# Folding the low half of the 64-row final hidden block into the spare partitions of the down projection's high operand, with the matching weight load, split and matmul changes

A Trainium2 kernel in raw Bass, reviewed for correctness before it was run.

## The reference

~~~python
import numpy as np
import jax
import jax.numpy as jnp
def _softmax(x, axis=-1):
    return jax.nn.softmax(x, axis=axis)
def _gelu(x):
    return jax.nn.gelu(x, approximate=True)
def _silu(x):
    return jax.nn.silu(x)
def _sigmoid(x):
    return jax.nn.sigmoid(x)
def _layernorm(x, axis=-1, eps=1e-05):
    m = jnp.mean(x, axis=axis, keepdims=True)
    v = jnp.var(x, axis=axis, keepdims=True)
    return (x - m) / jnp.sqrt(v + eps)
def _scatter_add(tgt, idx, src, axis=0):
    return tgt.at[idx].add(src)
def _segment_sum(src, seg, n):
    return jax.ops.segment_sum(src, seg, n)
kernel_name = 'mk_decoder_preln_d1_seqx_r8_6490e1'
def setup_inputs(seed: int=0):
    np.random.seed(seed)
    _w = jnp.asarray
    def _rec_inputs():
        import jax
        import jax.numpy as jnp
        _rk = jax.random.key(seed)
        x = 7.22e-05 + 1 * jax.random.normal(jax.random.fold_in(_rk, 1), (16, 128, 256), jnp.float32)
        _lenS = 128 - jax.random.randint(jax.random.fold_in(_rk, 7), (16,), 0, max(1, 128 // 4) + 1, jnp.int32)
        _lenS2 = 128 - jax.random.randint(jax.random.fold_in(_rk, 8), (16,), 0, max(1, 128 // 4) + 1, jnp.int32)
        _ctx_512P = jax.random.normal(jax.random.fold_in(_rk, 11), (16, 16, 64), jnp.float32)
        _ctx_512c = jax.random.dirichlet(jax.random.fold_in(_rk, 511), 0.3 * jnp.ones((16,), jnp.float32), (16, 128))
        _ctx_512t = jnp.einsum('bsk,bkd->bsd', _ctx_512c, _ctx_512P)
        _ctx_512t = _ctx_512t * jax.lax.rsqrt(jnp.mean(jnp.square(_ctx_512t)) + 1e-12) * 0.953939
        ctx_512 = -0.000514642 + 1.00011 * (_ctx_512t + 0.3 * jax.random.normal(jax.random.fold_in(_rk, 611), (16, 128, 64), jnp.float32))
        return (x, ctx_512)
    x, ctx_512 = _rec_inputs()
    def _L0_attn_setup():
        import jax, jax.numpy as jnp
        import numpy as np
        B, T, C, H = (4, 256, 256, 32)
        N = C // H
        N_LAYER, LAYER_ID = (24, 12)
        EPS = 1e-05 * 64
        key = jax.random.key(seed)
        ks = jax.random.split(key, 8)
        r01 = LAYER_ID / (N_LAYER - 1)
        r10 = 1.0 - LAYER_ID / N_LAYER
        ddd = np.arange(C, dtype=np.float64) / C
        maa_k = (1.0 - ddd ** r10).astype(np.float32)
        maa_v = (1.0 - (ddd ** r10 + 0.3 * r01)).astype(np.float32)
        maa_r = (1.0 - ddd ** (0.5 * r10)).astype(np.float32)
        maa_g = maa_r.copy()
        h = np.arange(H, dtype=np.float64)
        time_decay = (-6.0 + 5.0 * (h / (H - 1)) ** (0.7 + 1.3 * r01)).astype(np.float32)
        time_faaaa = (r01 * (1.0 - h / (H - 1))).astype(np.float32)
        s = C ** (-0.5)
        lin = lambda k: jax.random.normal(k, (C, C), jnp.float32) * s
        z = jnp.zeros((C,), jnp.float32)
        return dict(x=jax.random.normal(ks[0], (B, T, C), jnp.float32), Wr=lin(ks[1]), br=z, Wk=lin(ks[2]), bk=z, Wv=lin(ks[3]), bv=z, Wg=lin(ks[4]), bg=z, Wo=lin(ks[5]), bo=z, ln_g=jnp.ones((C,), jnp.float32), ln_b=z, maa_k=jnp.asarray(maa_k), maa_v=jnp.asarray(maa_v), maa_r=jnp.asarray(maa_r), maa_g=jnp.asarray(maa_g), time_decay=jnp.asarray(time_decay), time_faaaa=jnp.asarray(time_faaaa))
    _L0_attn_all = _L0_attn_setup()
    _L0_attn_in = {k: v for k, v in _L0_attn_all.items() if k in ('Wr', 'br', 'Wk', 'bk', 'Wv', 'bv', 'Wg', 'bg', 'Wo', 'bo', 'ln_g', 'ln_b', 'maa_k', 'maa_v', 'maa_r', 'maa_g', 'time_decay', 'time_faaaa')}
    del _L0_attn_all
    def _L0_xattn_setup():
        import jax, jax.numpy as jnp
        import numpy as np
        B, S, H, NH, L = (2, 256, 256, 16, 64)
        HD = H // NH
        key = jax.random.key(seed)
        k1, k2, k3, k4, k5 = jax.random.split(key, 5)
        scale = 0.02
        return {'q': jax.random.normal(k1, (B, S, H), dtype=jnp.float32), 'latent_kv': jax.random.normal(k2, (B, S, L), dtype=jnp.float32), 'Wq': jax.random.normal(k3, (H, H), dtype=jnp.float32) * scale, 'Wkv_expand': jax.random.normal(k4, (2 * H, L), dtype=jnp.float32) * scale, 'Wout': jax.random.normal(k5, (H, H), dtype=jnp.float32) * scale}
    _L0_xattn_all = _L0_xattn_setup()
    _L0_xattn_in = {k: v for k, v in _L0_xattn_all.items() if k in ('Wq', 'Wkv_expand', 'Wout')}
    del _L0_xattn_all
    def _L0_ffn_setup():
        import jax, jax.numpy as jnp
        import numpy as np
        E = 8
        TOP_K = 2
        H = 256
        I = 176
        SI = 704
        key = jax.random.key(seed)
        ks = jax.random.split(key, 9)
        s = lambda fan_in: 1.0 / np.sqrt(fan_in)
        return {'hidden_states': jax.random.normal(ks[0], (4, 256, H), dtype=jnp.float32), 'router_w': jax.random.normal(ks[1], (E, H), dtype=jnp.float32) * s(H), 'w_gate': jax.random.normal(ks[2], (E, H, I), dtype=jnp.float32) * s(H), 'w_up': jax.random.normal(ks[3], (E, H, I), dtype=jnp.float32) * s(H), 'w_down': jax.random.normal(ks[4], (E, I, H), dtype=jnp.float32) * s(I), 'sw_gate': jax.random.normal(ks[5], (H, SI), dtype=jnp.float32) * s(H), 'sw_up': jax.random.normal(ks[6], (H, SI), dtype=jnp.float32) * s(H), 'sw_down': jax.random.normal(ks[7], (SI, H), dtype=jnp.float32) * s(SI), 'shared_gate_w': jax.random.normal(ks[8], (H,), dtype=jnp.float32) * s(H)}
    _L0_ffn_all = _L0_ffn_setup()
    _L0_ffn_in = {k: v for k, v in _L0_ffn_all.items() if k in ('router_w', 'w_gate', 'w_up', 'w_down', 'sw_gate', 'sw_up', 'sw_down', 'shared_gate_w')}
    del _L0_ffn_all
    return {'x': x, 'ctx_512': ctx_512, 'L0_attn_Wr': _L0_attn_in['Wr'], 'L0_attn_br': _L0_attn_in['br'], 'L0_attn_Wk': _L0_attn_in['Wk'], 'L0_attn_bk': _L0_attn_in['bk'], 'L0_attn_Wv': _L0_attn_in['Wv'], 'L0_attn_bv': _L0_attn_in['bv'], 'L0_attn_Wg': _L0_attn_in['Wg'], 'L0_attn_bg': _L0_attn_in['bg'], 'L0_attn_Wo': _L0_attn_in['Wo'], 'L0_attn_bo': _L0_attn_in['bo'], 'L0_attn_ln_g': _L0_attn_in['ln_g'], 'L0_attn_ln_b': _L0_attn_in['ln_b'], 'L0_attn_maa_k': _L0_attn_in['maa_k'], 'L0_attn_maa_v': _L0_attn_in['maa_v'], 'L0_attn_maa_r': _L0_attn_in['maa_r'], 'L0_attn_maa_g': _L0_attn_in['maa_g'], 'L0_attn_time_decay': _L0_attn_in['time_decay'], 'L0_attn_time_faaaa': _L0_attn_in['time_faaaa'], 'L0_xattn_Wq': _L0_xattn_in['Wq'], 'L0_xattn_Wkv_expand': _L0_xattn_in['Wkv_expand'], 'L0_xattn_Wout': _L0_xattn_in['Wout'], 'L0_ffn_router_w': _L0_ffn_in['router_w'], 'L0_ffn_w_gate': _L0_ffn_in['w_gate'], 'L0_ffn_w_up': _L0_ffn_in['w_up'], 'L0_ffn_w_down': _L0_ffn_in['w_down'], 'L0_ffn_sw_gate': _L0_ffn_in['sw_gate'], 'L0_ffn_sw_up': _L0_ffn_in['sw_up'], 'L0_ffn_sw_down': _L0_ffn_in['sw_down'], 'L0_ffn_shared_gate_w': _L0_ffn_in['shared_gate_w']}
def reference(x, ctx_512, L0_attn_Wr, L0_attn_br, L0_attn_Wk, L0_attn_bk, L0_attn_Wv, L0_attn_bv, L0_attn_Wg, L0_attn_bg, L0_attn_Wo, L0_attn_bo, L0_attn_ln_g, L0_attn_ln_b, L0_attn_maa_k, L0_attn_maa_v, L0_attn_maa_r, L0_attn_maa_g, L0_attn_time_decay, L0_attn_time_faaaa, L0_xattn_Wq, L0_xattn_Wkv_expand, L0_xattn_Wout, L0_ffn_router_w, L0_ffn_w_gate, L0_ffn_w_up, L0_ffn_w_down, L0_ffn_sw_gate, L0_ffn_sw_up, L0_ffn_sw_down, L0_ffn_shared_gate_w):
    import jax
    import jax.numpy as jnp
    def _L0_attn_ref(x, Wr, br, Wk, bk, Wv, bv, Wg, bg, Wo, bo, ln_g, ln_b, maa_k, maa_v, maa_r, maa_g, time_decay, time_faaaa):
        import jax, jax.numpy as jnp
        import numpy as np
        B, T, C, H = (4, 256, 256, 32)
        N = C // H
        N_LAYER, LAYER_ID = (24, 12)
        EPS = 1e-05 * 64
        Bx, Tx, Cx = x.shape
        Q = 32 if Tx % 32 == 0 else 128 if Tx % 128 == 0 else Tx
        nc = Tx // Q
        xx = jnp.pad(x, ((0, 0), (1, 0), (0, 0)))[:, :Tx] - x
        xk = x + xx * maa_k
        xv = x + xx * maa_v
        xr = x + xx * maa_r
        xg = x + xx * maa_g
        r = (xr @ Wr.T + br).reshape(Bx, Tx, H, N).transpose(0, 2, 1, 3)
        k = (xk @ Wk.T + bk).reshape(Bx, Tx, H, N).transpose(0, 2, 3, 1)
        v = (xv @ Wv.T + bv).reshape(Bx, Tx, H, N).transpose(0, 2, 1, 3)
        g = jax.nn.silu(xg @ Wg.T + bg)
        w = jnp.exp(-jnp.exp(time_decay))
        u = time_faaaa
        t = jnp.arange(Q)
        ws = (w ** Q)[None, :, None, None]
        wkv = (w[:, None] ** (Q - 1 - t))[None, :, None, :]
        wb = (w[:, None] ** t)[None, :, :, None]
        diff = t[:, None] - t[None, :]
        pw = w[:, None, None] ** jnp.maximum(diff - 1, 0)
        Wm = jnp.where(diff > 0, pw, jnp.where(diff == 0, u[:, None, None], 0.0))
        r_c = r.reshape(Bx, H, nc, Q, N).transpose(2, 0, 1, 3, 4)
        k_c = k.reshape(Bx, H, N, nc, Q).transpose(3, 0, 1, 2, 4)
        v_c = v.reshape(Bx, H, nc, Q, N).transpose(2, 0, 1, 3, 4)
        def step(state, chunk):
            rr, kk, vv = chunk
            att = rr @ kk * Wm
            y = att @ vv + rr @ state * wb
            state = ws * state + kk * wkv @ vv
            return (state, y)
        state0 = jnp.zeros((Bx, H, N, N), x.dtype)
        _, ys = jax.lax.scan(step, state0, (r_c, k_c, v_c))
        y = ys.transpose(1, 2, 0, 3, 4).reshape(Bx, H, Tx, N)
        y = y.transpose(0, 2, 1, 3).reshape(Bx, Tx, Cx)
        z = y.reshape(Bx * Tx, H, N)
        mu = z.mean(-1, keepdims=True)
        var = z.var(-1, keepdims=True)
        zn = ((z - mu) * jax.lax.rsqrt(var + EPS)).reshape(Bx, Tx, Cx)
        y = (zn * ln_g + ln_b) * g
        return y @ Wo.T + bo
    def _L0_xattn_ref(q, latent_kv, Wq, Wkv_expand, Wout):
        import jax, jax.numpy as jnp
        import numpy as np
        B, S, H, NH, L = (2, 256, 256, 16, 64)
        HD = H // NH
        b, sq, _ = q.shape
        sk = latent_kv.shape[1]
        qp = q @ Wq.T
        kv = latent_kv @ Wkv_expand.T
        k, v = jnp.split(kv, 2, axis=-1)
        qh = qp.reshape(b, sq, NH, HD).transpose(0, 2, 1, 3)
        kh = k.reshape(b, sk, NH, HD).transpose(0, 2, 1, 3)
        vh = v.reshape(b, sk, NH, HD).transpose(0, 2, 1, 3)
        inv_sqrt_d = 1.0 / jnp.sqrt(jnp.float32(HD))
        scores = jnp.einsum('bhqd,bhkd->bhqk', qh, kh) * inv_sqrt_d
        causal = jnp.tril(jnp.ones((sq, sk), dtype=bool))
        scores = jnp.where(causal, scores, jnp.finfo(scores.dtype).min)
        attn = jax.nn.softmax(scores, axis=-1)
        out = jnp.einsum('bhqk,bhkd->bhqd', attn, vh)
        out = out.transpose(0, 2, 1, 3).reshape(b, sq, H)
        return out @ Wout.T
    def _L0_ffn_ref(hidden_states, router_w, w_gate, w_up, w_down, sw_gate, sw_up, sw_down, shared_gate_w):
        import jax, jax.numpy as jnp
        import numpy as np
        E = 8
        TOP_K = 2
        H = 256
        I = 176
        SI = 704
        B, S, Hd = hidden_states.shape
        x = hidden_states.reshape(-1, Hd)
        shared = jnp.einsum('ts,sh->th', jax.nn.silu(x @ sw_gate) * (x @ sw_up), sw_down)
        logits = x @ router_w.T
        probs = jax.nn.softmax(logits.astype(jnp.float32), axis=-1)
        top_w, top_i = jax.lax.top_k(probs, TOP_K)
        top_w = top_w / jnp.sum(top_w, axis=-1, keepdims=True)
        combine = jnp.sum(jax.nn.one_hot(top_i, E, dtype=x.dtype) * top_w[..., None].astype(x.dtype), axis=1)
        h = jax.nn.silu(jnp.einsum('th,ehi->eti', x, w_gate)) * jnp.einsum('th,ehi->eti', x, w_up)
        expert_out = jnp.einsum('eti,eih->eth', h, w_down)
        routed = jnp.einsum('eth,te->th', expert_out, combine)
        shared_out = jax.nn.sigmoid(x @ shared_gate_w)[:, None] * shared
        return (routed + shared_out).reshape(B, S, Hd)
    x = x + _L0_attn_ref(_layernorm(x, axis=-1), L0_attn_Wr, L0_attn_br, L0_attn_Wk, L0_attn_bk, L0_attn_Wv, L0_attn_bv, L0_attn_Wg, L0_attn_bg, L0_attn_Wo, L0_attn_bo, L0_attn_ln_g, L0_attn_ln_b, L0_attn_maa_k, L0_attn_maa_v, L0_attn_maa_r, L0_attn_maa_g, L0_attn_time_decay, L0_attn_time_faaaa)
    x = x + _L0_xattn_ref(_layernorm(x, axis=-1), ctx_512, L0_xattn_Wq, L0_xattn_Wkv_expand, L0_xattn_Wout)
    x = x + _L0_ffn_ref(_layernorm(x, axis=-1), L0_ffn_router_w, L0_ffn_w_gate, L0_ffn_w_up, L0_ffn_w_down, L0_ffn_sw_gate, L0_ffn_sw_up, L0_ffn_sw_down, L0_ffn_shared_gate_w)
    return x
_drawn_inputs = setup_inputs
def setup_inputs(seed=0):
    import zlib
    import numpy as np
    out = dict(_drawn_inputs(seed))
    spreads = {'L0_attn_br': (0.0, 0.1),
     'L0_attn_bk': (0.0, 0.1),
     'L0_attn_bv': (0.0, 0.1),
     'L0_attn_bg': (0.0, 0.1),
     'L0_attn_bo': (0.0, 0.1),
     'L0_attn_ln_g': (1.0, 0.2),
     'L0_attn_ln_b': (0.0, 0.1)}
    factors = {'L0_xattn_Wq': 30.839}
    for name, (base, spread) in spreads.items():
        noise = np.random.default_rng([zlib.crc32(name.encode()), seed]).standard_normal(out[name].shape)
        drawn = base * np.exp(spread * noise) if base else spread * noise
        out[name] = jnp.asarray(drawn.astype(out[name].dtype))
    for name, factor in factors.items():
        out[name] = (out[name] * factor).astype(out[name].dtype)
    return out
~~~

## The kernel before

This version passed the check below.

Parts that the change does not touch are left out, as marked.

~~~python
from contextlib import ExitStack
import concourse.bass as bass
from concourse import mybir
F32 = mybir.dt.float32
F32R = mybir.dt.float32r
BF16 = mybir.dt.bfloat16
I32 = mybir.dt.int32
ALU = mybir.AluOpType
ACT = mybir.ActivationFunctionType
AX = mybir.AxisListType.X
P = 128
NEG = -1.0e30
def decoder_layer(nc, x, ctx_in, Wr, br, Wk, bk, Wv, bv, Wg, bg, Wo, bo, ln_g, ln_b,
                  maa_k, maa_v, maa_r, maa_g, time_decay, time_faaaa, Wq, Wkv, Wout,
                  router_w, w_gate, w_up, w_down, sw_gate, sw_up, sw_down, shared_gate_w, out):
    B, T, C = x.shape
    H = time_decay.shape[0]
    N = C // H
    L = ctx_in.shape[2]
    XH = 16
    XD = C // XH
    E, _, I = w_gate.shape
    SI = sw_gate.shape[1]
    KC = C // P
    GB = 4
    NG = B // GB
    GT = GB * T
    HT = GT // 2
    NR = E * I
    NF = NR + SI
    FB = -(-NF // P)
    FP = FB * P
    FN = 2 * FB
    TICKS = FN + 2
    LN_EPS = 1e-5
    GN_EPS = 1e-5 * 64
    assert T == P and KC == 2 and GT == 512 and N == 8 and XD == 16 and NF - (FB - 1) * P == 64
    es = ExitStack()
    with es:
        def sb(name, shape, dt):
            return es.enter_context(nc.sbuf_tensor(name, shape, dt))
# ... lines 42 to 45 left out
        def sem(name):
            return es.enter_context(nc.semaphore(name))
# ... lines 48 to 68 left out
        BR, BK, BG, LNG, LNB, MR, MK, MV, MG = range(9)
# ... lines 70 to 79 left out
        CWS = 3
# ... lines 81 to 90 left out
        A = sb("A", [P, 10240], F32)
# ... lines 92 to 97 left out
        XX = A[:, 2048:3072].rearrange("p (k b t) -> p k b t", k=KC, b=GB)
        vt = tokx
        gact = A[:, 3072:4096].rearrange("p (k n) -> p k n", k=KC)
        VW = 4 * N
# ... lines 102 to 110 left out
        QT = GT // 2
# ... lines 112 to 134 left out
        SWAP = list(range(XD, 2 * XD)) + list(range(XD))
# ... lines 136 to 138 left out
        S = sb("S", [P, 400], F32)
# ... lines 140 to 159 left out
        cwD = nc.dram_tensor("cw_rows", (NG, E + 1, GT), F32, kind="Internal").ap()
        PSB = es.enter_context(nc.psum_tensor("bank", [P, 8, 512], F32))
        PS = [PSB[:, i, :] for i in range(8)]
# ... lines 163 to 166 left out
        w_in = [sem(f"w_in{n}") for n in range(9)]
        f_in = [sem(f"f_in{n}") for n in range(8)]
        ident_made = sem("ident_made")
        consts = sem("consts")
# ... lines 171 to 185 left out
        f_hi = sem("f_hi")
        f_lo = [sem("f_lo_dve"), sem("f_lo_pool")]
        x_in = sem("x_in")
        xres_in = sem("xres_in")
# ... lines 190 to 273 left out
        R_EXP = 14
        R_STEPS = 20
        GN_STEPS = 13
        HEADVAR_MADE = 2 + 1 + 3
        CONSTS = HEADVAR_MADE + 1 + 3 * GB + 2 + 2 + E + 9 + 3
        block = es.enter_context(nc.Block())
        sq = [Wr, Wk, Wv, Wg, Wo, Wq, Wout]
        W_V, W_O, W_Q, W_OUT, W_KV, W_RT = 2, 4, 5, 6, 7, 8
# ... lines 282 to 285 left out
        W_BANK = [0, 1, 5, 6, 7, 0, 1, 6, 7]
        W_SINCE = {W_Q: 0, W_OUT: 1, W_KV: 3, W_RT: W_O}
        W_EARLY = 4
        SCORE_BANKS = [0, 1, 3, 2, 5, 6, 7]
# ... lines 290 to 292 left out
        RB = NR // P
        SB = SI // P
        NU = (FB - 1) * P
        FW = [(wGh, wGl, rawG, 0, FP), (wGh, wGl, rawG, 1, FP), (wUh, wUl, rawU, 0, NU), (wUh, wUl, rawU, 1, NU)]
        FD = [(0, 6), (6, RB), (RB, RB + SB)]
        NFW = len(FW) + len(FD) + 1
        def split_part(n, pool_side):
            hi, lo, raw, k, width = FW[n]
            w = slice(FCUT, width) if pool_side else slice(0, FCUT)
            return hi[:, k, w], lo[:, k, w], raw[:, k, w]
        FCUT = 2 * NF // 3
        def packed(n):
            return n % FB == FB - 1
        def hidden(n):
            return slice(0, P // 2) if packed(n) else slice(0, P)
        def up_part(bank, n):
            return bank[P // 2:P, 0:HT] if packed(n) else bank[:, HT:GT]
        def split_hi(n):
            if n < 4:
                hi, lo, raw, k, width = FW[n]
                return hi[:, k, 0:width], raw[:, k, 0:width]
            if n < 7:
                j0, j1 = FD[n - 4]
                return wDh[:, j0:j1, :], rawD[:, j0:j1, :]
            return wDh[0:64, FB - 1, :], rawD[0:64, FB - 1, :]
        def expert_rows(j):
            cuts = sorted({j * P, min((j + 1) * P, NF)} | {n * I for n in range(1, E + 1) if j * P < n * I < (j + 1) * P})
            return [(a - j * P, b - j * P, min(a // I, E)) for a, b in zip(cuts, cuts[1:])]
        def cw_bank(g):
            return 6 if g + 1 < NG else 1
        CW_DMAS = [len(expert_rows(n % FB)) for n in range(FN)]
        def cwb_landed(g, n):
            c = g * FN + n
            return 16 * sum(CW_DMAS[m % FN] for m in range(c % CWS, c + 1, CWS))
        LAST_C = (NG - 1) * FN
        AHEAD = 10
        SILU_AHEAD = 8
        LAST_BANKS = [5, 6, 2, 3, 4]
        LAST_HB, LAST_HT, LAST_CW = 12, 6, 8
        hb_last = A[:, R2:R2 + LAST_HB * HT].rearrange("p (s n) -> p s n", s=LAST_HB)
        cwb_last = A[:, LAST_HT * 2 * HT:LAST_HT * 2 * HT + LAST_CW * HT].rearrange("p (s n) -> p s n", s=LAST_CW)
        def last_cwb_landed(n):
            return 16 * sum(CW_DMAS[m] for m in range(n % LAST_CW, n + 1, LAST_CW))
        POINTS = ["n0", "n1", "n2", "n3", "n4", "n5"] + [f"x{b}{p}" for b in range(GB) for p in "abc"] + ["y0", "r0", "r1", "r2", "r3"]
        COUNT = dict(n0=1, n1=2, n2=2, n3=2, n4=1, n5=1, y0=2, r0=2, r1=1, r2=1, r3=1)
# ... lines 338 to 344 left out
        SPLIT_AT_END = dict(act=("y0",) + tuple(f"x{b}b" for b in range(GB)), pool=("n2", "y0") + tuple(f"x{b}b" for b in range(GB)))
        def split_late(engine, g, n):
            return 1 <= n <= FN and not any(n - 1 == ticks_at(g, p)[-1] for p in SPLIT_AT_END[engine])
        HIGH_AT = dict(n1=(3, 4), n2=(5, 6, 7))
        LOW_AT = dict(n5=(1, 2, 3), x0a=(0,))
        LOW_POOL_AT = dict(n5=(3,))
        DOWN_PIECES = [(j, min(j + 2, FB - 1)) for j in range(0, FB - 1, 2)] + [(FB - 1, FB)]
        @block.sync
        def _(sp):
# ... lines 354 to 365 left out
            for n, v in ((LNG, ln_g), (LNB, ln_b)):
                with nc.allow_non_contiguous_dma(reason="256 values"):
                    sp.dma_start(cols[:, n, :], v.rearrange("(k p) -> p k", p=P)).then_inc(edge_in, 16)
            sp.dma_start(boB[:], bo.partition_broadcast(P)).then_inc(edge_in, 16)
            for n in range(W_EARLY):
                sp.wait_ge(w_in[n], 16)
            for w, (raw, we, ws) in enumerate(((rawG, w_gate, sw_gate), (rawU, w_up, sw_up))):
                for k in range(KC):
                    ks = slice(k * P, (k + 1) * P)
                    sp.dma_start(raw[:, k, 0:NR].rearrange("p (e i) -> p e i", e=E), we[:, ks, :].rearrange("e p i -> p e i")).then_inc(f_in[2 * w + k], 16)
                    if w == 0:
                        sp.dma_start(raw[:, k, NR:NF], ws[ks, :]).then_inc(f_in[k], 16)
                        sp.dma_start(raw[:, k, NF:FP], sw_up[ks, NU - NR:SI]).then_inc(f_in[k], 16)
                    else:
                        sp.dma_start(raw[:, k, NR:NU], ws[ks, 0:NU - NR]).then_inc(f_in[2 + k], 16)
            for n, ((j0, j1), src) in enumerate(zip(FD, (wd, wd, sw_down))):
                s0 = (j0 - (RB if j0 >= RB else 0)) * P
                sp.dma_start(rawD[:, j0:j1, :], src[s0:s0 + (j1 - j0) * P, :].rearrange("(j p) c -> p j c", p=P)).then_inc(f_in[4 + n], 16)
            sp.dma_start(rawD[0:64, FB - 1, :], sw_down[SB * P:SI, :]).then_inc(f_in[7], 16)
            def ffn_tick(f, n):
                c = f * FN + n
                if n < FN:
                    if c >= CWS:
                        sp.wait_ge(h_scaled, c - CWS + 1)
                    for a, b, e in expert_rows(n % FB):
                        hs = slice((n // FB) * HT, (n // FB + 1) * HT)
                        sp.dma_start(cwb[a:b, c % CWS, :], cwD[f, e, hs].partition_broadcast(b - a)).then_inc(cwb_in[c % CWS], 16)
                for half, when in ((0, FB + 8), (1, TICKS - 1)):
                    if n == when:
                        sp.wait_ge(x3_ready, f * 2 + half + 1)
                        bs = slice(f * GB + 2 * half, f * GB + 2 * half + 2)
                        sp.dma_start(out[bs].rearrange("b t c -> t b c"), res[:, f % 2, 2 * half:2 * half + 2, :]).then_inc(out_done, 16)
            def point(g, name):
                if g:
                    for n in ticks_at(g, name):
                        ffn_tick(g - 1, n)
            for g in range(NG):
# ... lines 403 to 422 left out
            for n in range(FN):
                if n >= LAST_CW:
                    sp.wait_ge(h_scaled, LAST_C + n - LAST_CW + 1)
                for a, b, e in expert_rows(n % FB):
                    hs = slice((n // FB) * HT, (n // FB + 1) * HT)
                    sp.dma_start(cwb_last[a:b, n % LAST_CW, :], cwD[NG - 1, e, hs].partition_broadcast(b - a)).then_inc(last_cwb_in[n % LAST_CW], 16)
                if n == FN - 1:
                    for half in range(2):
                        sp.wait_ge(x3_ready, (NG - 1) * 2 + half + 1)
                        bs = slice((NG - 1) * GB + 2 * half, (NG - 1) * GB + 2 * half + 2)
                        sp.dma_start(out[bs].rearrange("b t c -> t b c"), res[:, (NG - 1) % 2, 2 * half:2 * half + 2, :]).then_inc(out_done, 16)
            sp.wait_ge(out_done, 32 * NG)
        @block.gpsimd
        def _(pool):
# ... lines 437 to 456 left out
            VPAD_MADE = done[0]
# ... lines 458 to 490 left out
            for b in range(GB):
                rows = headsel[32 * b:32 * b + 32]
                made(pool.memset(rows, 1.0))
                for base, sign in ((0, 1), (N - 1, -1)):
                    made(pool.affine_select(out=rows, in_=rows, compare_op=ALU.is_ge, fill=0.0, base=base,
                                            pattern=[[sign * P, KC], [sign, P]], channel_multiplier=-sign * N))
            made(pool.memset(selc[:], 0.0))
# ... lines 498 to 501 left out
            def decay_cut_half(n):
                hs = slice(n * H // 2, (n + 1) * H // 2)
                pool.wait_ge(decay_exp, n + 1)
                pool.affine_select(out=decay[:, hs, :], in_=decay[:, hs, :], compare_op=ALU.is_gt, fill=0.0, base=0,
                                   pattern=[[0, H // 2], [1, P]], channel_multiplier=-1).then_inc(decay_cut, 1)
            def diagonal(n):
                hs = slice(H // 2 + n * H // 4, H // 2 + (n + 1) * H // 4)
                pool.wait_ge(decay_cut, 2)
                pool.wait_ge(bonus_made, n + 1)
                pool.tensor_tensor(decay[:, hs, :], decay[:, hs, :], bonus[:, n * H // 4:(n + 1) * H // 4, :], ALU.add).then_inc(decay_high, 1)
            decay_cut_half(0)
            receptance(0, 0)
            receptance(0, 1)
            decay_cut_half(1)
            def low_part(f, n):
                c = f * FN + n
                pool.wait_ge(h_hi, c + 1)
                hr = hidden(n)
                pool.tensor_tensor(hT[hr, c % 2, 1, :], hb[hr, c % 2, :], hT[hr, c % 2, 0, :].bitcast(F32),
                                   ALU.subtract).then_inc(h_lo, 1)
            def ffn_tick(f, n):
                if split_late("pool", f + 1, n):
                    low_part(f, n - 1)
                if n < FN:
                    c = f * FN + n
                    pool.wait_ge(gu_used, c + 1)
                    pool.wait_ge(cwb_in[c % CWS], cwb_landed(f, n))
                    hr = hidden(n)
                    pool.tensor_tensor(hb[hr, c % 2, :], hb[hr, c % 2, :], cwb[hr, c % CWS, :], ALU.mult).then_inc(h_scaled, 1)
            def split_low(n):
                pool.wait_ge(f_hi, n + 1)
                hi, lo, raw = split_part(n, True)
                pool.tensor_tensor(lo, raw, hi.bitcast(F32), ALU.subtract).then_inc(f_lo[1], 1)
            def split_down(n):
                pool.wait_ge(f_hi, NFW)
                j0, j1 = DOWN_PIECES[n]
                rows = slice(0, 64) if j1 == FB else slice(0, P)
                pool.tensor_tensor(wDl[rows, j0:j1, :], rawD[rows, j0:j1, :], wDh[rows, j0:j1, :].bitcast(F32), ALU.subtract).then_inc(f_lo[1], 1)
            def point(g, name):
                if g:
                    for n in ticks_at(g, name):
                        ffn_tick(g - 1, n)
                    if name in SPLIT_AT_END["pool"]:
                        low_part(g - 1, n)
                else:
                    for n in LOW_POOL_AT.get(name, ()):
                        if name == "n5":
                            pool.wait_ge(xn_ready[1], GB)
                        split_low(n)
            for g in range(NG):
                for u in range(2, 8):
                    receptance(g, u)
                    if g == 1:
                        split_down(u)
                    if g == 0 and u == 2:
                        diagonal(0)
# ... lines 558 to 569 left out
                for w in range(2):
                    other = slice(XD, 2 * XD) if w == 0 else slice(0, XD)
                    pool.memset(xvp.rearrange("p b (h w) n -> p (b h) w n", w=2)[:, :, w, other], 1.0 if g else 0.0).then_inc(xvp_rest, 1)
                if g == 0:
# ... lines 574 to 599 left out
                for name in ("r0", "r1", "r2", "r3"):
                    point(g, name)
                if g + 1 < NG:
                    receptance(g + 1, 0)
                    receptance(g + 1, 1)
            def scale_last(n):
                hr = hidden(n)
                h = hb_last[hr, n % LAST_HB, :]
                pool.wait_ge(gu_used, LAST_C + n + 1)
                pool.wait_ge(last_cwb_in[n % LAST_CW], last_cwb_landed(n))
                pool.tensor_tensor(h, h, cwb_last[hr, n % LAST_CW, :], ALU.mult).then_inc(h_scaled, 1)
            scaled = 0
            for n in range(FN):
                while scaled < min(FN, n + 3 + min(5, n // 4)):
                    scale_last(scaled)
                    scaled += 1
                pool.wait_ge(h_hi, LAST_C + n + 1)
                hr = hidden(n)
                pool.tensor_tensor(hT_last[hr, n % LAST_HT, 1, :], hb_last[hr, n % LAST_HB, :],
                                   hT_last[hr, n % LAST_HT, 0, :].bitcast(F32), ALU.subtract).then_inc(h_lo, 1)
        @block.scalar
        def _(act):
            for n, src in enumerate(sq):
                act.dma_start(sq_raw[n], src.rearrange("(o p) i -> p o i", p=P)).then_inc(w_in[n], 16)
            act.wait_ge(decay_in, 16)
            act.activation(td, td, ACT.Exp).then_inc(td_exp, 1)
            def take_weight(n, dst):
                act.wait_ge(w_tp, n + 1)
                act.activation(dst, PS[W_BANK[n]][:, :].rearrange("p (i o) -> p i o", i=KC), ACT.Copy).then_inc(w_taken, 1)
            take_weight(0, wA[:, 0])
            take_weight(1, wA[:, 1])
            take_weight(3, wA[:, 3])
            def mixed_input(g):
                act.wait_ge(xn_turned[0], g * 4 + 4)
                act.wait_ge(edge_zero, g + 1)
                act.activation(xnT[:, 0, :, 1:T + 1], PS[2][:, :].rearrange("p (b t) -> p b t", b=GB), ACT.Copy).then_inc(xnT_first, 1)
                if g == 1:
                    act.activation(xnT[:, 1, :, 1:T + 1], PS[3][:, :].rearrange("p (b t) -> p b t", b=GB), ACT.Copy).then_inc(xnT_second, 1)
            def take_rk(g, key):
                if g == 0 and not key:
                    act.wait_ge(row_in, 16 * 8)
                for m in range(2) if not key else ():
                    act.wait_ge(proj_done, g * 8 + m + 1)
                    act.activation(rT[:, m, :], PS[r_bank(g, m)][:, :], ACT.Identity, bias=cols[:, BR, m:m + 1]).then_inc(r_ready, 1)
# ... lines 644 to 666 left out
            def high_part(f, n):
                c = f * FN + n
                act.wait_ge(h_scaled, c + 1)
                if c >= 2:
                    act.wait_ge(down_done, c - 1)
                act.activation(hT[hidden(n), c % 2, 0, :], hb[hidden(n), c % 2, :], ACT.Copy).then_inc(h_hi, 1)
            def ffn_tick(f, n):
                if split_late("act", f + 1, n):
                    high_part(f, n - 1)
                if n < FN:
                    c = f * FN + n
                    act.wait_ge(gu_ready, c + 1)
                    if c >= 2:
                        act.wait_ge(h_lo, c - 1)
                    act.activation(hb[hidden(n), c % 2, :], PS[5 + c % 2][hidden(n), 0:HT], ACT.Silu).then_inc(silu_done, 1)
            def silu_last(n):
                act.wait_ge(gu_ready, LAST_C + n + 1)
                if n >= LAST_HB:
                    act.wait_ge(h_lo, LAST_C + n - LAST_HB + 1)
                act.activation(hb_last[hidden(n), n % LAST_HB, :], PS[LAST_BANKS[n % 5]][hidden(n), 0:HT], ACT.Silu).then_inc(silu_done, 1)
            def split_high(n):
                act.wait_ge(f_in[n], 48 if n < 2 else 32 if n < 4 else 16)
                if n == 4:
                    act.wait_ge(w_tp, 9)
                hi, raw = split_hi(n)
                act.activation(hi, raw, ACT.Copy).then_inc(f_hi, 1)
            def point(g, name):
                if g:
                    for n in ticks_at(g, name):
                        ffn_tick(g - 1, n)
                    if name in SPLIT_AT_END["act"]:
                        if name[0] == "x":
                            act.activation(spare, mhalf[:, 0:1], ACT.Exp).then_inc(exp_table, 1)
                        high_part(g - 1, n)
                else:
                    for n in HIGH_AT.get(name, ()):
                        split_high(n)
            def decay_powers(n):
                if n == 0:
                    act.wait_ge(td_neg, 1)
# ... lines 707 to 834 left out
            for n in range(FN):
                act.wait_ge(h_scaled, LAST_C + n + 1)
                if n >= LAST_HT:
                    act.wait_ge(down_done, LAST_C + n - LAST_HT + 1)
                act.activation(hT_last[hidden(n), n % LAST_HT, 0, :], hb_last[hidden(n), n % LAST_HB, :], ACT.Copy).then_inc(h_hi, 1)
                if n + SILU_AHEAD < FN:
                    silu_last(n + SILU_AHEAD)
        @block.tensor
        def _(pe):
            mm = nc.tensor.matmul
            def turn_weight(n):
                pe.wait_ge(w_in[n], 32 if n in (W_KV, W_RT) else 16)
# ... lines 847 to 862 left out
            def turn_norm(s, g, src, bank):
                for b in range(GB):
# ... lines 865 to 867 left out
                    last.then_inc(xn_turned[s], 1)
            def idle_product(n, bank, early=False):
                for _ in range(n):
                    if early:
                        mm(PS[bank][:, 0:P], ident[:], ident[:], start=True, stop=True)
                    else:
                        mm(PS[bank][:, :], identb[:], identb[:].unsqueeze(1).to_broadcast([P, 4, P]), start=True, stop=True)
            RING = [4, 2, 3]
            def project(g, i, parts=range(2)):
                for m in parts:
                    n = 2 * i + m
                    bank = PS[r_bank(g, m) if i == 0 else g_bank(g, m) if i == 3 else RING[n % 3]]
                    if n == 0 and g >= 2:
                        pe.wait_ge(*attend_released(g - 1, GB))
                    elif n == 3 or n == 4:
                        pe.wait_ge(r_ready, g * 2 + n - 2)
                    elif n == 5 or n == 6:
                        pe.wait_ge(k_ready, g * 2 + n - 4)
                    elif n == 7:
                        pe.wait_ge(v_ready, g * 2 + 1)
                    for k in range(KC):
                        c = 2 * i + k
                        pe.wait_ge(xm_ready, g * 8 + c + 1)
                        if i == 2:
                            for b in range(2):
                                t = slice((2 * m + b) * T, (2 * m + b + 1) * T)
                                last = mm(bank[:, b * C:(b + 1) * C], xm[:, c % 4, t], wA[:, i, k, :],
                                          start=k == 0 and b == 0, stop=k == 1, skip_group_check=True)
                        else:
                            last = mm(bank[:, :], wA[:, i, k, m * P:(m + 1) * P], xm[:, c % 4, :], start=k == 0, stop=k == 1)
                    last.then_inc(proj_done, 1)
            def three(out_ap, wh, wl, xh, xl, start, stop, skip=False):
                mm(out_ap, wh, xh, start=start, stop=False, skip_group_check=skip)
                mm(out_ap, wh, xl, start=False, stop=False, skip_group_check=skip)
                return mm(out_ap, wl, xh, start=False, stop=stop, skip_group_check=skip)
            def gate_up(f, n):
                c, hf, j = f * FN + n, n // FB, n % FB
                js, t = slice(j * P, (j + 1) * P), slice(hf * HT, (hf + 1) * HT)
                if n == 0:
                    pe.wait_ge(xTf_hi, f * 2 + 2)
# ... lines 908 to 914 left out
                        pe.wait_ge(gu_used, c - 4)
                elif c >= 2:
                    pe.wait_ge(gu_used, c - 1)
                for a, wh, wl in ((0, wGh, wGl), (HT, wUh, wUl)):
                    if a and packed(n):
                        break
                    for k in range(KC):
                        last = three(bank[:, a:a + HT], wh[:, k, js], wl[:, k, js], xTf[:, 0, k, t], xTf[:, 1, k, t],
                                     k == 0, k == 1, True)
                last.then_inc(gu_ready, 1)
            def down(f, n):
                c, hf, j = f * FN + n, n // FB, n % FB
                if j == 0 and c:
                    pe.wait_ge(x3_ready, f * 2 + hf)
                pe.wait_ge(h_lo, c + 1)
                if c == 0:
                    pe.wait_ge(f_lo[1], len(FW) + len(DOWN_PIECES))
                h2 = hT[:, c % 2] if f < NG - 1 else hT_last[:, n % LAST_HT]
                hr = hidden(n)
                hi, lo = h2[hr, 0, :], h2[hr, 1, :]
                for b in range(2):
                    t = slice(b * T, (b + 1) * T)
                    o = PS[7][:, b * C:(b + 1) * C]
                    mm(o, hi[:, t], wDh[hr, j, :], start=(j == 0 and b == 0), stop=False, skip_group_check=True)
                    mm(o, hi[:, t], wDl[hr, j, :], start=False, stop=False, skip_group_check=True)
                    last = mm(o, lo[:, t], wDh[hr, j, :], start=False, stop=j == FB - 1, skip_group_check=True)
                last.then_inc(down_done, 1)
            def ffn_tick(f, n):
                if n < FN:
                    gate_up(f, n)
                if 2 <= n < FN + 2:
                    down(f, n - 2)
            def point(g, name):
                if g:
                    for n in ticks_at(g, name):
                        ffn_tick(g - 1, n)
            def turn_routing(g):
                pe.wait_ge(cw_ready, g + 1)
                for b in range(GB):
                    last = nc.tensor.transpose(PS[cw_bank(g)][0:E + 1, b * T:(b + 1) * T], cw[:, b, :], ident[:])
                last.then_inc(cw_turned, 1)
            pe.wait_ge(ident_made, 1)
            idle_product(8, 7, True)
            for n in range(W_EARLY):
# ... lines 959 to 971 left out
            for g in range(NG):
                def scores(u):
                    m, t = u // 4, slice((u % 4) * T, (u % 4 + 1) * T)
                    if u == 0:
                        if g == 0:
                            pe.wait_ge(w_taken, taken_by_act(8))
                    if u == 0 or u == 4:
                        pe.wait_ge(k_ready, g * 2 + m + 1)
                    pe.wait_ge(rbd_ready, g * 8 + u + 1)
                    for i in range(4):
# ... lines 982 to 997 left out
                        elif n == 6 and g >= 2:
                            pe.wait_ge(x3_ready, (g - 1) * 2)
                        rows = slice(32 * i, 32 * i + 32)
                        mm(PS[SCORE_BANKS[n % 7]][:, :], kT[rows, m, t], rbd[rows, u % 2, :, :], start=True, stop=True).then_inc(s_ready, 1)
                def mixed(u):
                    b, e = u % 4, u // 2
# ... lines 1004 to 1007 left out
                    for j in range(4):
                        for i in range(4):
                            a = (4 * i + j) * VW - j * N
                            last = mm(PS[4][32 * i:32 * i + 32, (b % 2) * T:(b % 2 + 1) * T], vpad[:, u % 2, a:a + VW],
                                      att[:, (u % 2) * 4 + i, j * T:(j + 1) * T], start=j == 0, stop=j == 3, skip_group_check=True)
                    last.then_inc(y_part, 1)
                def variance(e):
                    m, pair = e // 2, e % 2
                    pe.wait_ge(y_squared, g * 4 + e + 1)
                    for q in range(2):
                        b = 2 * pair + q
                        last = mm(PS[4][32 * b:32 * b + 32, (2 + m) * P:(3 + m) * P], headvar[:, m, :], y_sq[:, q * T:(q + 1) * T],
                                  start=True, stop=True, skip_group_check=True)
                    last.then_inc(var_done, 1)
                scores(0)
# ... lines 1023 to 1037 left out
                for m in range(2):
                    for e in range(2):
                        rows = slice(L * e, L * e + L)
                        mm(PS[1 + e][:, m * HT:(m + 1) * HT], wK[rows, m * P:(m + 1) * P], cT[rows, :], start=m == 0, stop=True,
                           skip_group_check=True).then_inc(kp_ready, 1)
                for q in range(2):
                    for e in range(2):
                        rows = slice(L * e, L * e + L)
                        last = mm(PS[3 if e == 0 else 0][:, q * C:(q + 1) * C], cT[rows, q * T:(q + 1) * T], wK[rows, C:2 * C],
                                  start=q == 0, stop=True, skip_group_check=True)
                        if q == 1:
                            last.then_inc(vp_ready, 1)
# ... lines 1050 to 1058 left out
                for m in range(2):
                    for b in range(GB):
                        rows = slice(32 * b, 32 * b + 32)
                        last = mm(PS[spread + b][:, m * P:(m + 1) * P], headsel[rows, m, :], gn_y[rows, :], start=True, stop=True,
                                  skip_group_check=True)
                    last.then_inc(rstd_spread, 1)
                point(g, "n2")
# ... lines 1066 to 1068 left out
                def out_projection(src, ready, w, banks, done):
                    for q in range(2):
                        for k in range(KC):
# ... lines 1072 to 1077 left out
                            for b in range(2):
                                t = slice((2 * q + b) * T, (2 * q + b + 1) * T)
                                last = mm(PS[banks[q]][:, b * C:(b + 1) * C], src[:, k, t], w[:, k, :], start=k == 0 and b == 0,
                                          stop=k == 1, skip_group_check=True)
                        last.then_inc(done, 1)
                out_projection(gact, [(y_gated, g * 2 + 1), (y_gated, g * 2 + 2)], wO, (4, 0), wo_ready)
# ... lines 1084 to 1092 left out
                for m in range(2):
# ... lines 1094 to 1096 left out
                    for k in range(KC):
                        mm(PS[3 + m][:, :], wQh[:, k, m * P:(m + 1) * P], xT1h[:, k, :], start=k == 0, stop=False)
                        mm(PS[3 + m][:, :], wQl[:, k, NU:FP], xT1h[:, k, :], start=False, stop=False)
                    for k in range(KC):
                        pe.wait_ge(xT1_lo, g * 2 + k + 1)
                        last = mm(PS[3 + m][:, :], wQh[:, k, m * P:(m + 1) * P], xT1l[:, k, :], start=False, stop=k == 1)
                    last.then_inc(qp_ready, 1)
                def query_scores(b):
                    t = slice(b * T, (b + 1) * T)
                    for i in range(4):
                        if g == 0 and b >= 2:
# ... lines 1108 to 1118 left out
                    for m in range(2):
                        for i in range(4):
                            rows = slice(32 * i, 32 * i + 32)
                            mm(PS[score_base(g, b) + i][:, m * 2 * P:(m + 1) * 2 * P], qT[rows, m, t], kbd[rows, m, :, t], start=False, stop=True,
                               skip_group_check=True).then_inc(x_scored, 1)
                def turn_maxima(b):
                    pe.wait_ge(nm_ready, g * 4 + b + 1)
# ... lines 1126 to 1241 left out
                else:
                    pe.wait_ge(f_lo[0], len(FW))
                    pe.wait_ge(f_lo[1], len(FW))
            for n in range(4, AHEAD):
                gate_up(NG - 1, n)
# ... lines 1247 to 1251 left out
        def _(dve):
# ... lines 1253 to 1276 left out
            def layer_apply(s, g, src, dst, batches=range(GB)):
                i = 0 if s == 0 else 1
                dve.wait_ge(ln_rstd[s], g + 1)
                for b in batches:
                    ts(dst[:, b, :], src[:, b, :], mv[:, i, b, 0:1], rstd[:, i, b:b + 1], ALU.subtract, ALU.mult).then_inc(xn_ready[s], 1)
            nc.vector.memset(rw_raw, 0.0).then_inc(rw_zero, 1)
            dve.wait_ge(consts, HEADVAR_MADE)
# ... lines 1284 to 1298 left out
            dve.wait_ge(head_step, 3)
            tt(bv_head, bv_head, b_mean.unsqueeze(2).to_broadcast([P, H, N]), ALU.subtract).then_inc(head_step, 1)
            def input_differences(g):
                if g != 1:
# ... lines 1303 to 1305 left out
                dve.wait_ge(xnT_first, g + 1)
                tt(XX[:, 0], xnT[:, 0, :, 0:T], xnT[:, 0, :, 1:T + 1], ALU.subtract).then_inc(xx_ready, 1)
                dve.wait_ge(xnT_second, g + 1)
                tt(XX[:, 1], xnT[:, 1, :, 0:T], xnT[:, 1, :, 1:T + 1], ALU.subtract).then_inc(xx_ready, 1)
            def mixed_input(g, c):
                i, k = c // 2, c % 2
# ... lines 1312 to 1343 left out
            for m in range(2):
                o = slice(m * P, (m + 1) * P)
                tt((wUh, wUl)[m][:, :, NU:FP], PS[W_BANK[W_Q]][:, :].rearrange("p (i o) -> p i o", i=KC)[:, :, o],
                   wQh[:, :, o].bitcast(F32), ALU.subtract).then_inc(wQ_low, 1)
            mixed_input(0, 6)
            mixed_input(0, 7)
# ... lines 1350 to 1358 left out
            def ffn_tick(f, n):
                if n - 2 in (FB - 1, FN - 1):
                    half = (n - 2) // FB
                    dve.wait_ge(down_done, f * FN + (half + 1) * FB)
                    r = res[:, f % 2, 2 * half:2 * half + 2, :]
                    tt(r, pair(PS[7]), r, ALU.add).then_inc(x3_ready, 1)
# ... lines 1365 to 1369 left out
            def point(g, name):
# ... lines 1371 to 1373 left out
                else:
                    for n in LOW_AT.get(name, ()):
                        dve.wait_ge(f_hi, n + 1)
                        hi, lo, raw = split_part(n, False)
                        tt(lo, raw, hi.bitcast(F32), ALU.subtract).then_inc(f_lo[0], 1)
            for g in range(NG):
                X = res[:, g % 2]
# ... lines 1381 to 1453 left out
                for k in range(KC):
                    dve.wait_ge(xT1_hi, g * 2 + k + 1)
                    tt(xT1l[:, k, :], PS[1 + k][:, :], xT1h[:, k, :].bitcast(F32), ALU.subtract).then_inc(xT1_lo, 1)
                point(g, "n5")
                def maxima(b):
# ... lines 1459 to 1468 left out
                    dve.wait_ge(nm_hi, g * 4 + b + 1)
                    tt(nm2[:, :, 1, :], nm4, nm2[:, :, 0, :], ALU.subtract).then_inc(nm_ready, 1)
                def attended(b):
                    dve.wait_ge(o_part, g * 4 + b + 1)
# ... lines 1473 to 1553 left out
                for k in range(2):
                    dve.wait_ge(xTf_hi, g * 2 + k + 1)
                    tt(xTf[:, 1, k, :], PS[k][:, :], xTf[:, 0, k, :].bitcast(F32), ALU.subtract).then_inc(xTf_lo, 1)
                point(g, "r2")
                point(g, "r3")
# ... lines 1559 to 1600 left out
            def residual_last(half):
                dve.wait_ge(down_done, LAST_C + (half + 1) * FB)
                r = res[:, (NG - 1) % 2, 2 * half:2 * half + 2, :]
                tt(r, pair(PS[7]), r, ALU.add).then_inc(x3_ready, 1)
# ... lines 1605 to 1610 left out
INPUTS = ['x', 'ctx_512', 'L0_attn_Wr', 'L0_attn_br', 'L0_attn_Wk', 'L0_attn_bk', 'L0_attn_Wv', 'L0_attn_bv', 'L0_attn_Wg',
# ... lines 1612 to 1615 left out
def kernel(**inputs):
# ... lines 1617 to 1621 left out
    for name in INPUTS:
        a = np.ascontiguousarray(inputs[name])
        arrays[f"in_{name}"] = a
        args.append(nc.dram_tensor(f"in_{name}", a.shape, mybir.dt.from_np(a.dtype), kind="ExternalInput").ap())
    shape = inputs['x'].shape
    args.append(nc.dram_tensor("out_x", shape, F32, kind="ExternalOutput").ap())
# ... lines 1628 to 1631 left out
~~~

## The change

The last hidden block of the FFN has only 64 live rows, so its down-projection matmuls used half of the array's contraction rows. The change puts the block's low part in partitions 64 to 127, beside the high part in 0 to 63, and loads the last 64 rows of `sw_down` into both halves of the weight block. One matmul against `wDh` then gives the high and low products together, and one against `wDl` gives the correction. The packed block therefore takes two matmuls per batch instead of three, with a small low-times-low term added.

~~~diff
--- before.py
+++ after.py
@@ -313,9 +313,9 @@
                 return hi[:, k, 0:width], raw[:, k, 0:width]
             if n < 7:
                 j0, j1 = FD[n - 4]
                 return wDh[:, j0:j1, :], rawD[:, j0:j1, :]
-            return wDh[0:64, FB - 1, :], rawD[0:64, FB - 1, :]
+            return wDh[:, FB - 1, :], rawD[:, FB - 1, :]
         def expert_rows(j):
             cuts = sorted({j * P, min((j + 1) * P, NF)} | {n * I for n in range(1, E + 1) if j * P < n * I < (j + 1) * P})
             return [(a - j * P, b - j * P, min(a // I, E)) for a, b in zip(cuts, cuts[1:])]
         def cw_bank(g):
@@ -380,9 +380,10 @@
                         sp.dma_start(raw[:, k, NR:NU], ws[ks, 0:NU - NR]).then_inc(f_in[2 + k], 16)
             for n, ((j0, j1), src) in enumerate(zip(FD, (wd, wd, sw_down))):
                 s0 = (j0 - (RB if j0 >= RB else 0)) * P
                 sp.dma_start(rawD[:, j0:j1, :], src[s0:s0 + (j1 - j0) * P, :].rearrange("(j p) c -> p j c", p=P)).then_inc(f_in[4 + n], 16)
-            sp.dma_start(rawD[0:64, FB - 1, :], sw_down[SB * P:SI, :]).then_inc(f_in[7], 16)
+            for w in range(2):
+                sp.dma_start(rawD[64 * w:64 * w + 64, FB - 1, :], sw_down[SB * P:SI, :]).then_inc(f_in[7], 16)
             def ffn_tick(f, n):
                 c = f * FN + n
                 if n < FN:
                     if c >= CWS:
@@ -516,9 +517,10 @@
             def low_part(f, n):
                 c = f * FN + n
                 pool.wait_ge(h_hi, c + 1)
                 hr = hidden(n)
-                pool.tensor_tensor(hT[hr, c % 2, 1, :], hb[hr, c % 2, :], hT[hr, c % 2, 0, :].bitcast(F32),
+                low = hT[P // 2:P, c % 2, 0, :] if packed(n) else hT[:, c % 2, 1, :]
+                pool.tensor_tensor(low, hb[hr, c % 2, :], hT[hr, c % 2, 0, :].bitcast(F32),
                                    ALU.subtract).then_inc(h_lo, 1)
             def ffn_tick(f, n):
                 if split_late("pool", f + 1, n):
                     low_part(f, n - 1)
@@ -534,10 +536,9 @@
                 pool.tensor_tensor(lo, raw, hi.bitcast(F32), ALU.subtract).then_inc(f_lo[1], 1)
             def split_down(n):
                 pool.wait_ge(f_hi, NFW)
                 j0, j1 = DOWN_PIECES[n]
-                rows = slice(0, 64) if j1 == FB else slice(0, P)
-                pool.tensor_tensor(wDl[rows, j0:j1, :], rawD[rows, j0:j1, :], wDh[rows, j0:j1, :].bitcast(F32), ALU.subtract).then_inc(f_lo[1], 1)
+                pool.tensor_tensor(wDl[:, j0:j1, :], rawD[:, j0:j1, :], wDh[:, j0:j1, :].bitcast(F32), ALU.subtract).then_inc(f_lo[1], 1)
             def point(g, name):
                 if g:
                     for n in ticks_at(g, name):
                         ffn_tick(g - 1, n)
@@ -614,9 +615,10 @@
                     scale_last(scaled)
                     scaled += 1
                 pool.wait_ge(h_hi, LAST_C + n + 1)
                 hr = hidden(n)
-                pool.tensor_tensor(hT_last[hr, n % LAST_HT, 1, :], hb_last[hr, n % LAST_HB, :],
+                low = hT_last[P // 2:P, n % LAST_HT, 0, :] if packed(n) else hT_last[:, n % LAST_HT, 1, :]
+                pool.tensor_tensor(low, hb_last[hr, n % LAST_HB, :],
                                    hT_last[hr, n % LAST_HT, 0, :].bitcast(F32), ALU.subtract).then_inc(h_lo, 1)
         @block.scalar
         def _(act):
             for n, src in enumerate(sq):
@@ -684,9 +686,9 @@
                 if n >= LAST_HB:
                     act.wait_ge(h_lo, LAST_C + n - LAST_HB + 1)
                 act.activation(hb_last[hidden(n), n % LAST_HB, :], PS[LAST_BANKS[n % 5]][hidden(n), 0:HT], ACT.Silu).then_inc(silu_done, 1)
             def split_high(n):
-                act.wait_ge(f_in[n], 48 if n < 2 else 32 if n < 4 else 16)
+                act.wait_ge(f_in[n], 48 if n < 2 else 32 if n < 4 or n == 7 else 16)
                 if n == 4:
                     act.wait_ge(w_tp, 9)
                 hi, raw = split_hi(n)
                 act.activation(hi, raw, ACT.Copy).then_inc(f_hi, 1)
@@ -929,16 +931,16 @@
                 pe.wait_ge(h_lo, c + 1)
                 if c == 0:
                     pe.wait_ge(f_lo[1], len(FW) + len(DOWN_PIECES))
                 h2 = hT[:, c % 2] if f < NG - 1 else hT_last[:, n % LAST_HT]
-                hr = hidden(n)
-                hi, lo = h2[hr, 0, :], h2[hr, 1, :]
+                hi, lo = h2[:, 0, :], h2[:, 1, :]
                 for b in range(2):
                     t = slice(b * T, (b + 1) * T)
                     o = PS[7][:, b * C:(b + 1) * C]
-                    mm(o, hi[:, t], wDh[hr, j, :], start=(j == 0 and b == 0), stop=False, skip_group_check=True)
-                    mm(o, hi[:, t], wDl[hr, j, :], start=False, stop=False, skip_group_check=True)
-                    last = mm(o, lo[:, t], wDh[hr, j, :], start=False, stop=j == FB - 1, skip_group_check=True)
+                    mm(o, hi[:, t], wDh[:, j, :], start=(j == 0 and b == 0), stop=False, skip_group_check=True)
+                    last = mm(o, hi[:, t], wDl[:, j, :], start=False, stop=packed(n), skip_group_check=True)
+                    if not packed(n):
+                        last = mm(o, lo[:, t], wDh[:, j, :], start=False, stop=False, skip_group_check=True)
                 last.then_inc(down_done, 1)
             def ffn_tick(f, n):
                 if n < FN:
                     gate_up(f, n)
~~~

## The check

The check is the build for the chip, then a run in the instruction-level simulator with its race detector on. The run must end, and the outputs must be finite and agree with the reference within bounds. The ways it can end:

A. it passes
B. a data race: two accesses to the same memory (SBUF, PSUM or DRAM) that nothing orders, a PSUM bank conflict among them
C. a semaphore race: a wait that different increments can meet, or an increment or clear that is not ordered with a wait and can change what the wait sees
D. deadlock or hang: instructions wait on each other for ever, whether the build finds the cycle, the simulator stops, or the run times out
E. NaN or inf turns up in an output or on the way
F. wrong values: finite, but they differ from the reference by more than the check allows
G. a read of memory that was never written or still holds another tile's data, or an access out of bounds
H. the build refuses the kernel: no space, an operand or instruction that the hardware rules do not allow, or a check of the builder such as low-precision accumulation
I. the chip stops the program with an error

## The review, before the run

Sizes first. `NF` = 2112, `FB` = 17 and `FN` = 34. `packed(n)` holds for n = 16 and n = 33, and only there does `hidden(n)` give rows 0:64.

**Algebra of the packed block.** Rows 0:64 of `hT[..., 0, :]` hold the high part, and rows 64:128 now hold the low part. `wDh[:, 16]` holds the same 64 weight rows twice. The first matmul gives hi·Wh + lo·Wh, and the second gives hi·Wl + lo·Wl. The old three terms are all present, and lo·Wl is a harmless extra.

**Initialised operands.** Rows 64:128 of block 16 now need data in `rawD`, `wDh` and `wDl`.
- `rawD` gets both halves from `for w in range(2)`.
- `wDh` gets all rows from `split_hi(7)`.
- `wDl` gets all rows from `split_down`, whose row restriction is gone.
- The upper rows of `hT` are written by `low_part` before `h_lo`, on which `down` waits.

No half is missed.

**`f_in[7]`.** Two DMAs add 16 each, so the total is 32. `split_high` waits for 32 when `n == 7`, so neither DMA alone can meet it. This is the pattern already used for `f_in[0]`, with 48. Pool reads `rawD` only after `f_hi` reaches `NFW` = 8, so DMA to ACT to Pool is ordered.

**`wDh` rows 64:128.** `act.wait_ge(w_tp, 9)` at n == 4 precedes `split_high(7)` in ACT's program. A weight staged there and read by the counted turns would be finished with.

**`hT` slot reuse, groups before the last.** For packed tick c, Pool writes rows 64:128 of plane 0 in slot c % 2.
- The previous writer and reader are ACT's high part and PE's `down` of c−2. `high_part` waits for `down_done >= c - 1`, and Pool waits for `h_hi >= c + 1`, so Pool is behind both.
- The next writer is ACT at c+2. It waits for `down_done >= c + 1`, and that `down` waited for `h_lo >= c + 1`. Pool's write is therefore ordered through PE.

**`hT_last`.** n = 16 uses slot 4 and n = 33 uses slot 3. ACT waits for `LAST_C + n - LAST_HT + 1`, which covers `down` of n−6. The same chain holds.

**`hb` reuse.** `h_lo` still rises once per tick, so the waits in `ffn_tick` and `silu_last` keep their meaning. Pool's read of its own scaled `hb` is behind `h_hi`, and ACT raised that after `h_scaled`. A real semaphore path therefore lies between the two Pool instructions.

**Counts.** `f_hi` has 8, `f_lo[1]` still gets 9 increments from `DOWN_PIECES`, and `down_done` gets one per tick. No new cyclic wait appears.

**PSUM flags.** `start` still occurs only at j == 0, b == 0 in bank 7. `stop=packed(n)` equals the old `j == FB - 1`. `last` is always the final matmul issued, so `down_done` covers the tick. Bank 7 is read after 17 or 34 of them, as before.

**Partition offsets.** The Pool subtraction reads two inputs starting at partition 0 and writes 64 partitions starting at 64. Shapes are [64, 256] on all three operands. The inputs share a start partition, and the output is aligned to a quadrant. The new matmuls contract 128 rows from partition 0, like every other block. Output stays in the `hT` tensor, so its dtype is unchanged.

**Least trust.** Two places remain. The first is the Pool instruction whose output half differs from its input half; the visible code has no earlier Pool example. The Trainium skill's GPSIMD Engine Reference says each core works on its native 16 partitions, which leaves room for doubt. The second is hidden aliasing. This kernel stores `Wq`'s low part in the unused columns `NU:FP` of `wUh` and `wUl`. The old hole at partitions 64:128 of block 16 could likewise hold something in lines not shown. Nothing visible does, and such a tenant would have to sit in exactly those 64 partitions.

Chances: A 0.88, B 0.03, C 0.01, D 0.01, E 0.01, F 0.02, G 0.01, H 0.03, I 0.00.

Forecast: A

## The result

The version failed with a data race.

~~~text
RaceCondition: Serialization hazard (Pool instruction with Q7 core 0 writing SBUF partitions 64-79 then Pool instruction with Q7 core 4 writing SBUF partitions 64-79): the earlier instruction is Pool instruction #151 and engine Pool is only synchronized with Pool instructions through #150 when the current instruction issues; two Q7 cores both reading, or both writing, the same 16 SBUF partitions at the same time can corrupt data and hang the Pool engine (seen on trn2 hardware). Make the Pool engine wait for the earlier instruction's completion before it issues the current one.
Earlier instruction:
I-805 :  PL TensorTensor wait:S[h_hi]>=17 out=[dt.float32r@hT_set+65536:[[1024, 64], [1, 256]]] in=[dt.float32@hb_set:[[512, 64], [1, 256]], dt.float32@hT_set:[[1024, 64], [1, 256]]] op=AluOpType.subtract  update:S[h_lo]++1
Current instruction:
I-807 :  PL TensorScalarAffineSelect wait:S[p_exp]>=21 out=[dt.float32@A_set:[[10240, 128], [1, 512]]] in=[R[Pool_zero], dt.float32@A_set:[[10240, 128], [1, 512]]] base=0 pattern=[[0, 4], [1, 128]] channel_multiplier=-1 compare_op=AluOpType.is_ge fill_value=nan  update:S[p_ready]++1
~~~

## The repair

A later version passed the same check. Against the failing version:

~~~diff
--- before.py
+++ after.py
@@ -515,18 +515,20 @@
             receptance(0, 1)
             decay_cut_half(1)
             def low_part(f, n):
                 c = f * FN + n
                 pool.wait_ge(h_hi, c + 1)
                 hr = hidden(n)
                 low = hT[P // 2:P, c % 2, 0, :] if packed(n) else hT[:, c % 2, 1, :]
                 pool.tensor_tensor(low, hb[hr, c % 2, :], hT[hr, c % 2, 0, :].bitcast(F32),
                                    ALU.subtract).then_inc(h_lo, 1)
+                if packed(n):
+                    pool.wait_ge(h_lo, c + 1)
             def ffn_tick(f, n):
                 if split_late("pool", f + 1, n):
                     low_part(f, n - 1)
                 if n < FN:
                     c = f * FN + n
                     pool.wait_ge(gu_used, c + 1)
                     pool.wait_ge(cwb_in[c % CWS], cwb_landed(f, n))
                     hr = hidden(n)
                     pool.tensor_tensor(hb[hr, c % 2, :], hb[hr, c % 2, :], cwb[hr, c % CWS, :], ALU.mult).then_inc(h_scaled, 1)
@@ -610,21 +612,26 @@
                 pool.wait_ge(last_cwb_in[n % LAST_CW], last_cwb_landed(n))
                 pool.tensor_tensor(h, h, cwb_last[hr, n % LAST_CW, :], ALU.mult).then_inc(h_scaled, 1)
             scaled = 0
             for n in range(FN):
                 while scaled < min(FN, n + 3 + min(5, n // 4)):
                     scale_last(scaled)
                     scaled += 1
                 pool.wait_ge(h_hi, LAST_C + n + 1)
                 hr = hidden(n)
+                if packed(n):
+                    pool.wait_ge(h_scaled, LAST_C + scaled)
+                    pool.wait_ge(h_lo, LAST_C + n)
                 low = hT_last[P // 2:P, n % LAST_HT, 0, :] if packed(n) else hT_last[:, n % LAST_HT, 1, :]
                 pool.tensor_tensor(low, hb_last[hr, n % LAST_HB, :],
                                    hT_last[hr, n % LAST_HT, 0, :].bitcast(F32), ALU.subtract).then_inc(h_lo, 1)
+                if packed(n):
+                    pool.wait_ge(h_lo, LAST_C + n + 1)
         @block.scalar
         def _(act):
             for n, src in enumerate(sq):
                 act.dma_start(sq_raw[n], src.rearrange("(o p) i -> p o i", p=P)).then_inc(w_in[n], 16)
             act.wait_ge(decay_in, 16)
             act.activation(td, td, ACT.Exp).then_inc(td_exp, 1)
             def take_weight(n, dst):
                 act.wait_ge(w_tp, n + 1)
                 act.activation(dst, PS[W_BANK[n]][:, :].rearrange("p (i o) -> p i o", i=KC), ACT.Copy).then_inc(w_taken, 1)
~~~

## Which parts matter

Each of these was run through the same check:

- only the part of the repair at lines 524 to 524 (from `def ffn_tick(f, n):`) of the failing version: failed with a data race, as before
- only the part of the repair at lines 619 to 619 (from `low = hT_last[P // 2:P, n % LAST_HT, 0, :] if packed(n) else hT_last[:`) of the failing version: failed with a data race, as before
- only the part of the repair at lines 622 to 622 (from `@block.scalar`) of the failing version: failed with a data race, as before
- the repair without its part at lines 524 to 524 (from `def ffn_tick(f, n):`) of the failing version: failed with a data race, as before
- the repair without its part at lines 619 to 619 (from `low = hT_last[P // 2:P, n % LAST_HT, 0, :] if packed(n) else hT_last[:`) of the failing version: failed with a data race, as before
- the repair without its part at lines 622 to 622 (from `@block.scalar`) of the failing version: failed with a data race, as before

## Why

**The fault.** For a packed block, `low_part` now moves data across partitions on Pool. It reads `hb[hr, ...]` and `hT[hr, c % 2, 0, :]` with `hr` = rows 0:64, and writes `low = hT[P // 2:P, c % 2, 0, :]`, rows 64:128. The message shows how that is executed: Q7 core 0 writes partitions 64-79, which a full-height Pool instruction gives to core 4. Before the change, inputs and output were all rows 0:64, so each core wrote the partitions it read.

**The reported pair.** I-805 waits for `h_hi` >= 17. The code waits for `c + 1`, so c = 16, which is f = 0, n = 16, the first packed tick. Its output offset of 65536 with a row of 1024 elements is partition 64, plane 0 of slot 0, as `low` says. I-805 is Pool instruction #151.

The later Pool instruction, I-807, is an affine select over 128 partitions of `A_set`, in which core 4 writes 64-79. The wait printed on it is for `p_exp` >= 21, and the checker finds Pool synchronised only through #150 at that point. So core 0 may still be writing 64-79 for I-805 while core 4 writes the same partitions for I-807.

The two outputs are different tensors. The rule concerns two cores on the same 16 partitions, not shared bytes. Waits by PE and ACT on `h_lo` do not help this pair: the failing code has no wait by Pool on `h_lo` after this write, and by the message nothing else that Pool waited for covers #151.

**The last group.** The same write stands there with `hT_last[P // 2:P, n % LAST_HT, 0, :]`, and at n = 16 it has an exposed neighbour on each side.
- Before it: at n = 16 the inner loop runs to `scaled` = min(34, 16 + 3 + 4) = 23, so `scale_last(22)` is issued just ahead. The wait for `h_hi` covers scaling through tick 16, but not that of tick 22. Core 4 may still be writing for that multiply when core 0 starts on 64-79.
- After it: at n = 17 the bound is 24, so `scale_last(23)` follows, with waits on `gu_used` and `last_cwb_in` but none on `h_lo`.

**The repair.** All three parts are needed: each alone fails with a data race, and so does the repair without any one of them.
- Line 524, `pool.wait_ge(h_lo, c + 1)`, makes Pool wait for its own packed subtraction before any later Pool work. This removes the reported pair.
- Line 619 adds `pool.wait_ge(h_scaled, LAST_C + scaled)` and `pool.wait_ge(h_lo, LAST_C + n)`. They finish the multiplies that ran ahead and the previous subtraction before the cross-partition write.
- Line 622, `pool.wait_ge(h_lo, LAST_C + n + 1)`, closes the side after it.

In `low_part` no wait is added ahead of the write. The existing `h_hi` wait already implies the tick's own multiply, because ACT's `high_part` waited for `h_scaled`; the repaired version passes with no wait added there.

This is a cure: the waits are on completion increments of the instructions concerned, which is what the message asks for. The doubled weight rows, the wider splits, the `f_in[7]` count of 32 and the two-matmul `down` are untouched by the repair and passed with it.

**Not settled.** The messages of the partial runs are not shown, so which pair each stopped on is inferred from the code. Whether both waits at line 619 are needed, or the waits for n = 33, where Pool has no further work after the subtraction, was not run.

## On a chip

Probably real harm: the tool message says that two Q7 cores writing the same 16 partitions at once can corrupt data and hang the Pool engine, as seen on trn2 hardware. The Trainium skill's GPSIMD Engine Reference supports the missing order, since a core may start the next Pool instruction while others still write the last one; it does not itself describe this write-against-write case.

## The review in hindsight

The review put its finger on the right instruction: "the Pool instruction whose output half differs from its input half". It even cited the page on native partitions. It then left the matter as vague "room for doubt", gave B 0.03 and forecast A.

The step "Pool's write is therefore ordered through PE" is right for what it covers, the bytes of `hT` against ACT and PE. What is missing is a check of that write against Pool's own neighbours, which touch other buffers. The same GPSIMD page warns that consecutive Pool instructions are not a barrier between cores. From that, the next question was which core writes partitions 64:128 now, and which Pool instruction comes next.

The statement "A real semaphore path therefore lies between the two Pool instructions" covers only a tick's own multiply and subtraction. The printed last-group loop shows the rest: at n = 16 `scale_last(22)` has just been issued while `h_hi` covers tick 16, and `scale_last(23)` follows with no wait on `h_lo`. That is visible without the affine select, which lies in omitted lines. The checks of `f_in[7]`, initialisation and the algebra agree with the repaired version's pass.

## What to carry to other kernels

When a GpSimd instruction's output starts on other partitions than its inputs, work out which Q7 core reads and which writes each block of 16 partitions. Program order does not separate it from the Pool instructions before and after it, even if they use quite different tensors. Make Pool wait for the completion of earlier Pool work before such an instruction, and for its own completion after it, wherever an existing wait does not already imply this. Check every copy of the code path, since here the steady loop and the last group needed separate waits.
